# A change to a kernel

A Trainium2 kernel in raw Bass. Each change is traced through the code before it is run; then its result is given, and at the end why.

## The inputs

The reference program's inputs, by name, type and shape:

~~~text
x: float32 [3125, 256]
src: int32 [53125]
dst: int32 [53125]
edge_attr_10: float32 [53125, 10]
edge_attr_4: float32 [53125, 4]
edge_attr_64: float32 [53125, 64]
L0_gnn_W1l: float32 [512, 256]
L0_gnn_b1: float32 [512]
L0_gnn_W1r: float32 [512, 256]
L0_gnn_W2l: float32 [256, 512]
L0_gnn_b2: float32 [256]
L0_gnn_W2r: float32 [256, 512]
L1_gnn_W1: float32 [256, 576]
L1_gnn_b1: float32 [256]
L1_gnn_W2: float32 [256, 256]
L1_gnn_b2: float32 [256]
L1_gnn_W_ih: float32 [768, 256]
L1_gnn_b_ih: float32 [768]
L1_gnn_W_hh: float32 [768, 256]
L1_gnn_b_hh: float32 [768]
L2_gnn_eps: float32 [1]
L2_gnn_W1: float32 [256, 512]
L2_gnn_b1: float32 [512]
L2_gnn_W2: float32 [512, 256]
L2_gnn_b2: float32 [256]
L2_gnn_gamma: float32 [256]
L2_gnn_beta: float32 [256]
L3_gnn_w_00_0: float32 [64, 64]
L3_gnn_w_11_0: float32 [64, 64]
L3_gnn_w_01_1: float32 [64, 64]
L3_gnn_w_10_1: float32 [64, 64]
L3_gnn_fc_w1: float32 [10, 64]
L3_gnn_fc_w2: float32 [64, 1]
~~~

## The kernel

This version passes the check below. Parts that the changes do not touch are left out, as marked.

~~~python
from contextlib import ExitStack
import concourse.bass as bass
from concourse import mybir
F32 = mybir.dt.float32
I32 = mybir.dt.int32
ALU = mybir.AluOpType
ACT = mybir.ActivationFunctionType
AX = mybir.AxisListType
ds = bass.ds
P = 128
N_NODES = 3125
N_EDGES = 53125
D = 256
# ... lines 14 to 16 left out
RAD = 10
NT = -(-N_NODES // P)
NP = NT * P
LAST = N_NODES - (NT - 1) * P
GT = 8
RING = 2 * GT
TURNS = -(-N_EDGES // (P * RING))
ET = TURNS * RING
# ... lines 25 to 27 left out
ROWS = NP + P
# ... lines 29 to 31 left out
NB = 5
NTURNS = NT // NB
TMP = RING * SLOT // NB
GRP = GT * P
EQS = 4
MATRICES = 2 * EQS
# ... lines 38 to 44 stand in the diff
COEF = ALPHA * SILU_NORM / 8.0 / 4.0
PLAIN, GRU, ANG = range(3)
def gnn_program(nc, t_in, out):
    ctx = ExitStack()
    with ctx:
# ... lines 50 to 67 left out
        ident = sb("ident", [P, P])
# ... lines 69 to 80 left out
        rel = sb("rel", [P, ET])
# ... lines 82 to 101 left out
        hT = sb("hT", [P, 2 * NP])
# ... lines 103 to 118 left out
        qwin = sb("qwin", [P, 2, D])
# ... lines 120 to 128 left out
        inv_deg = sb("inv_deg", [P, NT])
        st = sb("st", [P, NB, 6])
        mv = sb("mv", [P, NB, 2])
        std = sb("std", [P, NB])
        rstd = sb("rstd", [P, NB])
        eps = sb("eps", [P, 1])
# ... lines 135 to 141 stand in the diff
        w1c = sb("w1c", [ED, D])
        fc1 = sb("fc1", [2 * RAD, 2 * MUL])
        fc2 = sb("fc2", [2 * MUL, 2])
        silu = z[:, :, :].rearrange("p a b -> p (a b)")[:, 0:GRP]
# ... lines 146 to 151 stand in the diff
            return ring[:, s * SLOT + a:s * SLOT + b]
        def tmp(j, a, b):
            return ring[:, j * TMP + a:j * TMP + b]
# ... lines 155 to 160 left out
        s_local = sem("s_local")
# ... lines 162 to 183 left out
        s_eq_act = sem("s_eq_act")
# ... lines 185 to 219 left out
        s_w = sem("s_w")
        s_wx = sem("s_wx")
        s_lnst, s_lnmv, s_lnrs, s_lnc = (sem(f"s_ln{q}") for q in ("st", "mv", "rs", "c"))
        s_sd = sem("s_sd")
        s_h = sem("s_h")
        s_tr = sem("s_tr")
        s_trc = sem("s_trc")
        s_tr2 = sem("s_tr2")
        s_trc2 = sem("s_trc2")
        s_m1, s_m2, s_m3 = (sem(f"s_m{q}") for q in (1, 2, 3))
        s_a1, s_a2, s_a3 = (sem(f"s_a{q}") for q in (1, 2, 3))
        s_v = [sem(f"s_v{q}") for q in range(8)]
        s_st = [sem(f"s_st{j}") for j in range(NB)]
# ... lines 233 to 235 left out
        s_bn = sem("s_bn")
# ... lines 237 to 239 left out
        def done(q, i, j):
            return NB + NT * q + NB * i + j + 1
        def freed(q, i, j):
            return NT * q + NB * i + j + 1
# ... lines 244 to 247 left out
        def node(i, j, width):
            return ds((NB * i + j) * width, width)
        def hT_at(i, j):
            return hT[:, :].rearrange("p (c n) -> p c n", c=2)[:, :, node(i, j, P)]
# ... lines 252 to 254 left out
        def pair(ap):
            return ap.rearrange("p (c n) -> p c n", c=2)
        def waited(eng):
            eng.sem_inc(s_waited[eng.engine], 1)
        NODE_TURNS = (0, NTURNS)
# ... lines 260 to 264 left out
        def stored(turns):
            return 16 + 16 * turns
# ... lines 267 to 272 left out
        def _(sp):
# ... lines 274 to 419 left out
            def gru_loads():
                for h in range(2):
                    gru_half(0, h)
                with sp.Fori(1, TURNS) as i:
                    for h in range(2):
                        sp.wait_ge(s_geq, RING * i - RING + GT * (h + 1))
                        waited(sp)
# ... lines 427 to 431 left out
                    sp.dma_start(table_gh[ds(i * P - P, P), :], gh_now).then_inc(s_ghst, 16)
# ... lines 433 to 440 left out
            sp.wait_ge(s_ghst, 16 * (NT + 1))
            def load_sums(i):
# ... lines 443 to 461 stand in the diff
            sp.wait_ge(s_m3, done(0, NTURNS - 1, NB - 1))
            sp.dma_start(wt[:, 0:1024], t_in["L2_w1"]).then_inc(s_w, 16)
            sp.dma_start(wt[:, 1024:2048], t_in["L2_w2"]).then_inc(s_w, 16)
# ... lines 465 to 471 stand in the diff
            with sp.Fori(*NODE_TURNS) as i:
                for j in range(NB):
                    sp.wait_ge(s_tr, freed(4, i, j))
                    sp.dma_start(tmp(j, 1280, 1536), table3[node(i, j, P), :]).then_inc(s_hin[j], 16)
            sp.wait_ge(s_a2, done(3, NTURNS - 1, NB - 1))
            sp.dma_start(wt[:, 0:1024], t_in["L3_w"]).then_inc(s_w, 16)
            with sp.Fori(*NODE_TURNS) as i:
                for j in range(NB):
                    sp.wait_ge(s_a2, done(4, i, j))
                    sp.dma_start(table4[node(i, j, P), :], tmp(j, 512, 1024)).then_inc(s_st[j], 16)
# ... lines 482 to 488 left out
            sp.dma_start(out[(NT - 1) * P:N_NODES, :], x[0:LAST, (NT - 1) * D:NT * D]).then_inc(s_end, 16)
            sp.wait_ge(s_end, 16 * (NTURNS + 1))
        @block.gpsimd
        def _(pool):
# ... lines 493 to 583 left out
            with pool.Fori(*NODE_TURNS) as i:
                for c in range(1, CHAINS):
                    for j in range(NB):
# ... lines 587 to 590 left out
                        waited(pool)
                        pool.dma_start(sums_at(j), sums_src[c][node(i, j, P), :],
                                       accum_op=ALU.add).then_inc(s_sums_add[j], 16)
            for j in range(NB):
                pool.wait_ge(s_st[j], stored(NTURNS * 4))
            dst_pass(3)
            for j in range(NB):
                pool.wait_ge(s_st[j], stored(NTURNS * 5))
            dst_pass(4)
        @block.scalar
        def _(act):
            for s in (s_h, s_a1, s_a2, s_a3, s_trc2):
# ... lines 603 to 606 left out
                act.sem_inc(s, 2)
# ... lines 608 to 628 stand in the diff
                act.wait_ge(s_g[v], landed(4, i, general))
                nc.scalar.activation(slot(v, 0, D), slot(v, 0, D), ACT.Copy,
                                     scale=coef_now[:, v // GT, 4 * (v % GT):4 * (v % GT) + 1]).then_inc(s_weigh, 1)
            def radial_hidden(i, h, first_bank):
                act.wait_ge(s_rad_m, group(0, i, h))
                act.wait_ge(s_rad_o, group(0, i, h - 2))
                nc.scalar.activation(silu[:, h * 512:h * 512 + 512], bank[first_bank + h][:, :], ACT.Silu,
                                     scale=RAD ** -0.5).then_inc(s_rad_a, 1)
# ... lines 637 to 643 left out
            def dst_pass(p):
# ... lines 645 to 664 left out
                with act.Else():
# ... lines 666 to 669 left out
                    def one_hot(i, v):
                        act.wait_ge(s_sum, tile(d, i, v - MATRICES))
                        nc.scalar.activation(matrix(v), iota_row[:, 0:P], ACT.Abs, scale=-1.0,
                                             bias=recv_now[:, v // GT, v % GT:v % GT + 1]).then_inc(s_abs, 1)
                        act.wait_ge(s_abs, (RING * i + v) // 2 + 1)
                        nc.scalar.activation(matrix(v), matrix(v), ACT.Relu, scale=-1.0,
                                             bias=ones[:, 0:1]).then_inc(s_eq_act, 1)
# ... lines 677 to 700 left out
            with act.Fori(*NODE_TURNS) as i:
                for j in range(NB):
                    act.wait_ge(s_tr, done(1, i, j))
                    act.wait_ge(s_m1, freed(0, i, j))
                    nc.scalar.copy(extra[:, j * D:j * D + D], bank[j][:, 0:256]).then_inc(s_trc2, 1)
                for j in range(NB):
                    act.wait_ge(s_hsum, done(0, i, j))
                    act.wait_ge(s_m2, freed(0, i, j))
                    act.wait_ge(s_st2[j], 16 + 16 * i)
                    nc.scalar.activation(tmp(j, 1024, 1536), tmp(j, 512, 1024), ACT.Relu).then_inc(s_a1, 1)
                for j in range(NB):
                    act.wait_ge(s_m2, done(0, i, j))
# ... lines 713 to 729 stand in the diff
                nc.scalar.activation(z[:, v % EQS, 0:D], z[:, v % EQS, 0:D], ACT.Relu).then_inc(s_z, 1)
# ... lines 731 to 748 left out
                    nc.scalar.copy(gh_now[:, 2 * D:3 * D], bank[7][:, 0:D]).then_inc(s_ghc, 1)
# ... lines 750 to 756 stand in the diff
                    nc.scalar.copy(tmp(j, 1024, 1280), bank[j][:, 0:256])
                    nc.scalar.copy(cnt_row[0:1, j, :], bank[j][0:1, 256:384]).then_inc(s_trc2, 1)
# ... lines 759 to 764 stand in the diff
                for j in range(NB):
# ... lines 766 to 773 stand in the diff
                    act.wait_ge(s_tr, done(4, i, j))
                    act.wait_ge(s_m1, freed(2, i, j))
                    nc.scalar.copy(tmp(j, 1024, 1280), bank[j][:, 0:256]).then_inc(s_trc2, 1)
                for j in range(NB):
                    act.wait_ge(s_m1, done(2, i, j))
                    for c in range(4):
                        mm = nc.scalar.activation(tmp(j, 512 + c * P, 512 + c * P + P), bank[j][:, c * P:c * P + P],
                                                  ACT.Relu, bias=wb[:, c:c + 1])
                    mm.then_inc(s_a1, 1)
                for j in range(NB):
                    act.wait_ge(s_m2, done(3, i, j))
                    for c in range(2):
                        mm = nc.scalar.activation(hT[:, ds(c * NP + (NB * i + j) * P, P)], bank[j][:, c * P:c * P + P],
                                                  ACT.Identity, bias=wb[:, 4 + c:5 + c])
# ... lines 788 to 811 stand in the diff
            for s in (s_tr, s_tr2, s_m1, s_m2, s_m3):
# ... lines 813 to 818 left out
            def transposes(j, src_at):
                for c in range(2):
                    mm = pe.transpose(bank[j][:, c * P:c * P + P], tmp(j, src_at + c * P, src_at + c * P + P), ident[:, :])
                return mm
            pe.wait_ge(s_grp, 2)
            for c in range(2):
                mm = pe.transpose(bank[7][0:NG, c * P:c * P + P], gmm[:, c, :], ident[:, :])
            mm.then_inc(s_grp_pe, 1)
            pe.wait_ge(s_grp, 6)
            pe.matmul(bank[7][:, 256:256 + 2 * NG], ones[0:NG, :], gdiag[:, :, :].rearrange("p a b -> p (a b)"),
                      start=True, stop=True).then_inc(s_grp_pe, 1)
            with pe.Fori(*NODE_TURNS) as i:
                for j in range(NB):
                    pe.wait_ge(s_h, done(0, i, j))
                    pe.wait_ge(s_trc, freed(0, i, j))
                    transposes(j, 256).then_inc(s_tr, 1)
            pe.wait_ge(s_local, 1)
            local = pe.value_load(local_i[0:1, 0:1], min_val=0, max_val=1)
            def product(p, i, v, to, start, stop, general=False):
                d = DST_PASSES[p]
# ... lines 839 to 842 left out
                if p == 4 and not general and v % 2:
                    pe.wait_ge(s_eq_act, GT * i + v // 2 + 1 + GT)
# ... lines 845 to 1041 left out
            pe.wait_ge(s_w, 16 * 21)
            with pe.Fori(*NODE_TURNS) as i:
                for j in range(NB):
                    pe.wait_ge(s_v[1], done(3, i, j))
                    pe.wait_ge(s_a2, freed(3, i, j))
                    transposes(j, 0).then_inc(s_tr, 1)
# ... lines 1048 to 1054 left out
                for j in range(NB):
                    pe.wait_ge(s_a1, done(2, i, j))
                    for o in range(2):
                        for c in range(4):
                            mm = pe.matmul(bank[j][:, o * P:o * P + P], wt[:, 1024 + c * D + o * P:1024 + c * D + o * P + P],
# ... lines 1060 to 1080 stand in the diff
            V = nc.vector
            V.memset(zero[:, :], 0.0)
            V.memset(ones[:, :], 1.0)
            V.memset(eps[:, :], EPS)
            V.memset(z[:, :, D:AW], 1.0)
            V.memset(outs[:, :, :], 0.0).then_inc(s_const_v, 1)
            for s in (s_lnst, s_lnmv, s_lnc, s_trc, s_hsum, *s_v[1:8]):
# ... lines 1088 to 1095 left out
            V.tensor_scalar(ident[:, :], iota_row[:, 0:P], iota_p[:, 0:1], None, ALU.is_equal)
            V.tensor_scalar(lower[:, :], iota_row[:, 0:P], iota_p[:, 0:1], None, ALU.is_lt).then_inc(s_const_v, 1)
            dve.wait_ge(s_load, LOADS)
# ... lines 1099 to 1104 stand in the diff
            dve.wait_ge(s_grp_pe, 1)
# ... lines 1106 to 1108 left out
            for c in range(2):
                V.tensor_scalar(gdiag[:, c, :], ident[0:NG, 0:NG], gmc[:, c:c + 1], None, ALU.mult).then_inc(s_grp, 1)
# ... lines 1111 to 1114 left out
            V.tensor_scalar(gbp[:, :], gbase[:, 0, :], iota_p[:, 0:1], None, ALU.add).then_inc(s_grp, 1)
            V.tensor_tensor(gwidth[:, :], gbase[:, 1, :], gbase[:, 0, :], ALU.subtract).then_inc(s_grp, 1)
# ... lines 1117 to 1120 left out
            V.tensor_scalar(local_f[:, :], gspan[:, :], float(WIN), None, ALU.is_lt).then_inc(s_grp, 1)
# ... lines 1122 to 1151 stand in the diff
                                ALU.is_equal).then_inc(s_deq, 1)
            def dup_count(q, i, v):
# ... lines 1154 to 1156 left out
                V.tensor_tensor_reduce(eq[:, v % EQS, 3, :], eq[:, v % EQS, 2, :], lower[:, :], 1.0, 0.0,
                                       ALU.mult, ALU.add, dup_col[:, v:v + 1]).then_inc(s_dcnt, 1)
                if v == RING - 1:
                    dve.wait_ge(s_dcnt, tile(q, i, v))
                    V.tensor_copy(dup[:, ds(RING * i, RING)], dup_col[:, :]).then_inc(s_dcol, 1)
            def dup_end(q, before, idx_f, sidx):
                dve.wait_ge(s_dcol, TURNS * (q + 1) + 1)
                V.tensor_scalar(dup[:, :], dup[:, :], 0.5, None, ALU.is_gt).then_inc(s_sidx, 1)
                V.tensor_scalar(spare, idx_f[:, :], -1.0, dump[:, 0:1], ALU.mult, ALU.add).then_inc(s_sidx, 1)
# ... lines 1166 to 1168 left out
                V.tensor_tensor(sidx, spare, idx_f[:, :], ALU.add).then_inc(s_sidx, 1)
                dve.wait_ge(s_sidx, before + 4)
            def duplicates_dst():
                with dve.Fori(*EDGE_TURNS) as i:
                    for h in range(2):
                        dve.wait_ge(s_rows_d[h], 16 * (i + 1))
                        for v in range(GT * h, GT * h + GT):
                            dup_matrix(0, i, v, rows_a, dst_f)
                            dup_count(0, i, v)
                dup_end(0, 0, dst_f, sidx_dst)
            local = dve.value_load(local_i[0:1, 0:1], min_val=0, max_val=1)
            with dve.If(local == 0):
                duplicates_dst()
            with dve.Else():
                V.tensor_tensor(rel[:, :].rearrange("p (g u) -> p g u", u=GT), grouped,
                                gbase[:, 0, :].unsqueeze(2).to_broadcast([P, NG, GT]), ALU.subtract).then_inc(s_sidx, 1)
# ... lines 1185 to 1197 left out
            def indices(p, k, sidx, second, last):
                i, h = k
                if sidx is not None:
                    V.tensor_copy(scatter_idx[:, h, :], sidx[:, ds(RING * i + GT * h, GT)])
                if last:
                    dve.sem_inc(s_gidx, 1)
                    return
                if p == 2:
                    dve.wait_ge(s_zadd, tile(0, i, GT * h - 1))
                elif p < 4:
                    dve.wait_ge(s_sum, tile(DST_PASSES[p], i, GT * h - 1))
                if second:
                    V.tensor_copy(gather_idx2[:, 1 - h, :], dst_i[:, ds(RING * i + GT * h + GT, GT)])
                V.tensor_copy(gather_idx[:, 1 - h, :], src_i[:, ds(RING * i + GT * h + GT, GT)]).then_inc(s_gidx, 1)
            def messages(i, v):
                for m in range(3):
                    for w in range(v, v + 4):
# ... lines 1215 to 1222 left out
                        V.scalar_tensor_tensor(into, part, coef_now[:, w // GT, k:k + 1], into,
                                               ALU.mult, ALU.add).then_inc(s_msg, 1)
            def dst_pass(p):
# ... lines 1226 to 1237 left out
                def extra_group(i, h, first_bank, last=False):
                    if p == 1 and h == 1 and not last:
                        dve.wait_ge(s_r2, i + 1)
                        V.tensor_tensor(x[:, ds(i * D, D)], x[:, ds(i * D, D)], bank[first_bank][:, 0:D], ALU.add
# ... lines 1242 to 1247 stand in the diff
                                      bank[first_bank + 2 + h][:, 0:GT].rearrange("p (u b) -> p u b", b=2)).then_inc(s_rad, 1)
                def receivers(i, h, of):
                    if p == 4:
                        V.tensor_copy(coef_now[:, h, :], coef_f[:, ds((RING * i + GT * h) * 4, GT * 4)]).then_inc(s_coefs, 1)
                    V.tensor_copy(recv_now[:, h, :], of[:, ds(RING * i + GT * h, GT)]).then_inc(s_recv, 1)
                    dve.wait_ge(s_recv, NG * d + 2 * i + h + 1)
                    if p == 4:
                        dve.wait_ge(s_coefs, group(0, i, h))
# ... lines 1256 to 1277 left out
                with dve.Else():
                    dve.wait_ge(s_sidx, 1)
                    def add_window(i, h):
                        low = dve.value_load(glo_i[0:1, ds(2 * i + h, 1)], min_val=0, max_val=NT - 1)
                        dve.wait_ge(s_shifted, group(d, i, h))
                        dve.wait_ge(s_added, group(d, i, h - 1))
                        for b in range(2):
                            at = agg[:, ds((low + b) * AW, w)]
                            mm = V.tensor_tensor(at, at, bank[6 + b][:, 0:w], ALU.add)
                        mm.then_inc(s_added, 1)
# ... lines 1288 to 1297 stand in the diff
                                if p < 4 or v % 2 == 0:
                                    dve.wait_ge(s_sum, tile(d, i, v - MATRICES))
                                    V.tensor_scalar(matrix(v), iota_row[:, 0:P],
                                                    recv_now[:, h, v % GT:v % GT + 1], None, ALU.is_equal).then_inc(s_eq, 1)
# ... lines 1302 to 1310 stand in the diff
                    turn(TURNS - 1, last=True)
# ... lines 1312 to 1314 left out
                if p == 3:
                    dve.wait_ge(s_rad, group(0, TURNS - 1, 1))
                    V.scalar_tensor_tensor(coef[:, :, :], coef[:, :, :], COEF,
                                           radial[:, :].unsqueeze(2).to_broadcast([P, ET, 4]),
# ... lines 1319 to 1326 left out
            for j in range(NB):
                dve.wait_ge(s_st[j], stored(NTURNS))
# ... lines 1329 to 1334 left out
            V.reciprocal(inv_deg[:, :], inv_deg[:, :]).then_inc(s_v[0], 1)
            dve.wait_ge(s_v[0], 1)
            dve.wait_ge(s_w, 16 * 5)
            with dve.Fori(*NODE_TURNS) as i:
                for j in range(NB):
                    dve.wait_ge(s_tr, freed(1, i, j))
                    V.tensor_scalar(tmp(j, 0, 256), agg[:, ds((NB * i + j) * AW, D)], inv_deg[:, ds(NB * i + j, 1)], None,
                                    ALU.mult).then_inc(s_v[1], 1)
                for j in range(NB):
                    dve.wait_ge(s_hin[j], 16 * (i + 1))
                    dve.wait_ge(s_m1, done(0, i, j))
                    V.tensor_tensor(tmp(j, 512, 1024), tmp(j, 512, 1024), bank[j][:, :], ALU.add).then_inc(s_hsum, 1)
            for j in range(NB):
                dve.wait_ge(s_st[j], stored(NTURNS * 2))
                dve.wait_ge(s_st2[j], 16 + 16 * NTURNS)
            make_ready(1)
# ... lines 1351 to 1373 stand in the diff
            make_ready(2)
# ... lines 1375 to 1416 left out
            with dve.Fori(*NODE_TURNS) as i:
# ... lines 1418 to 1421 left out
                for j in range(NB):
                    dve.wait_ge(s_a2, done(2, i, j))
                    V.tensor_tensor(extra[:, j * D:j * D + D], extra[:, j * D:j * D + D], tmp(j, 512, 768),
                                    ALU.mult).then_inc(s_v[2], 1)
                for j in range(NB):
                    dve.wait_ge(s_v[2], done(2, i, j))
                    dve.wait_ge(s_m3, done(0, i, j))
                    V.tensor_tensor(extra[:, j * D:j * D + D], extra[:, j * D:j * D + D], bank[j][:, 0:256],
                                    ALU.add).then_inc(s_v[3], 1)
                for j in range(NB):
                    dve.wait_ge(s_a3, done(0, i, j))
                    V.tensor_tensor(h1_at(j), h1_at(j), tmp(j, 256, 512), ALU.subtract).then_inc(s_v[6], 1)
                for j in range(NB):
                    V.tensor_tensor(x[:, node(i, j, D)], x[:, node(i, j, D)], tmp(j, 256, 512), ALU.add)
                    dve.wait_ge(s_v[6], done(0, i, j))
                    V.tensor_tensor(h1_at(j), h1_at(j), tmp(j, 768, 1024), ALU.mult).then_inc(s_v[7], 1)
                for j in range(NB):
                    dve.wait_ge(s_v[7], done(0, i, j))
                    V.tensor_tensor(x[:, node(i, j, D)], x[:, node(i, j, D)], h1_at(j), ALU.add).then_inc(s_v[5], 1)
                def first(j):
                    dve.wait_ge(s_v[5], done(0, i, j))
                ln(2, i, first)
# ... lines 1444 to 1465 stand in the diff
            mm.then_inc(s_bn, 1)
            dve.wait_ge(s_bn, 3)
            dve.wait_ge(s_bnsd, 1)
            V.reciprocal(bncol[:, 0, :], bncol[:, 2, :]).then_inc(s_bn, 1)
            dve.wait_ge(s_bn, 4)
            V.tensor_tensor(bncol[:, 1, :], bncol[:, 0, :], wb[:, 6:8], ALU.mult).then_inc(s_bn, 1)
            dve.wait_ge(s_bn, 5)
            dve.wait_ge(s_w, 16 * 22)
            for c in range(2):
# ... lines 1475 to 1493 stand in the diff
            dst_pass(4)
            dve.wait_ge(s_phase, 5)
            for c in range(NTURNS):
                to = x[:, c * NB * D:(c + 1) * NB * D].rearrange("p (k d) -> p k d", d=D)
                of = agg[:, c * NB * AW:(c + 1) * NB * AW].rearrange("p (k w) -> p k w", w=AW)
                V.tensor_tensor(to[:, :, 0:MUL], to[:, :, 0:MUL], of[:, :, 0:MUL], ALU.add)
                for m in range(3):
                    vec = to[:, :, MUL + m:D:3]
                    mm = V.tensor_tensor(vec, vec, of[:, :, MUL + m * MUL:2 * MUL + m * MUL], ALU.add)
                mm.then_inc(s_fin, 1)
def kernel(**inputs):
# ... lines 1505 to 1507 left out
    def get(name):
        return np.asarray(inputs[name])
# ... lines 1510 to 1515 left out
    def column(b):
        return np.ascontiguousarray(b.reshape(-1, P).T)
# ... lines 1518 to 1530 left out
    arrays = {
# ... lines 1532 to 1547 left out
        "L1_b1": get("L1_gnn_b1").reshape(1, D),
        "L1_w2": chunks(get("L1_gnn_W2").T),
        "L1_b2": get("L1_gnn_b2").reshape(1, D),
        "L1_wih": chunks(get("L1_gnn_W_ih").T),
        "L1_whh": chunks(get("L1_gnn_W_hh").T),
        "L1_b_ih": get("L1_gnn_b_ih").reshape(1, 3 * D),
        "L1_b_hh": get("L1_gnn_b_hh").reshape(1, 3 * D),
        "L2_w1": chunks(get("L2_gnn_W1")),
        "L2_w2": chunks(get("L2_gnn_W2")),
# ... lines 1557 to 1563 stand in the diff
        "fc_w2": twice(get("L3_gnn_fc_w2")),
    }
    nc = bacc.Bacc("TRN2", target_bir_lowering=False, num_devices=1)
    t_in = {}
    for name, a in arrays.items():
        t_in[name] = nc.dram_tensor(f"in_{name}", a.shape, mybir.dt.from_np(a.dtype), kind="ExternalInput").ap()
    out = nc.dram_tensor("out", (N_NODES, D), F32, kind="ExternalOutput").ap()
# ... lines 1571 to 1573 left out
~~~

## The check

Each version is built for the chip and then run in the instruction-level simulator with its race detector on. The run must end, and the outputs must be finite and agree with the reference within bounds. A version can fail by a data race, a semaphore race, a deadlock, NaN or inf, wrong values, a read of memory that it has not written, or a refusal by the build. The simulator fills memory that was never written with NaN and refuses most reads of bytes that still belong to an earlier tile.

## Change 1, to the kernel above

~~~diff
--- before.py
+++ after.py
@@ -38,7 +38,7 @@
 CHAINS = 4
 OUTS = 8
 ZEROS = 4
-BNC = 125
+BNC = N_NODES // NT
 EPS = 1e-5
 SILU_NORM = 1.679177
 ALPHA = (2.0 * MUL) ** -0.5
@@ -135,7 +135,7 @@
         cnt_row = sb("cnt_row", [1, NB, P])
         wt = sb("wt", [P, 4096])
         wb = sb("wb", [P, 272])
-        bnst = qwin[:, :, :].rearrange("p a b -> p (a b)")[:, 0:12 * (N_NODES // BNC)].rearrange(
+        bnst = qwin[:, :, :].rearrange("p a b -> p (a b)")[:, 0:12 * NT].rearrange(
             "p (c b s) -> p c b s", c=2, s=6)
         bnmv = sb("bnmv", [P, 2, 2])
         bncol = sb("bncol", [P, 3, 2])
@@ -146,6 +146,8 @@
         recv_now = sb("recv_now", [P, 2, GT])
         coef_now = sb("coef_now", [P, 2, 4 * GT])
         bank = [ctx.enter_context(nc.psum_tensor(f"bank{b}", [P, 512], F32)) for b in range(8)]
+        def output_at(j):
+            return bank[5 + j // 2][:, j % 2 * D:j % 2 * D + D]
         def matrix(v):
             return eq[:, v % EQS, v // EQS % 2, :]
         def slot(s, a, b):
@@ -443,19 +445,22 @@
                 for j in range(NB):
                     sp.wait_ge(s_tr, freed(3, i, j))
                     sp.dma_start(sums_at(j), sums_src[0][node(i, j, P), :]).then_inc(s_sums_in[j], 16)
-            def gru_phase(i, last=False):
+            def load_h(i):
                 for j in range(NB):
                     sp.wait_ge(s_v[5], freed(0, i, j))
                     sp.dma_start(tmp(j, 512, 1024), table_gh[node(i, j, P), 0:2 * D]).then_inc(s_hin[j], 16)
                     sp.dma_start(extra[:, j * D:j * D + D], table_gh[node(i, j, P), 2 * D:3 * D]).then_inc(s_hin[j], 16)
                     sp.dma_start(h1_at(j), table_h1[node(i, j, P), :]).then_inc(s_hin[j], 16)
+            def gru_phase(i, last=False):
                 if not last:
                     load_sums(i + 1)
+                    load_h(i + 1)
                 for j in range(NB):
                     sp.wait_ge(s_h, done(2, i, j))
                     sp.dma_start(table3[node(i, j, P), :], tmp(j, 256, 512)).then_inc(s_st[j], 16)
             load_sums(0)
             sp.wait_ge(s_phase, 3)
+            load_h(0)
             with sp.Fori(0, NTURNS - 1) as i:
                 gru_phase(i)
             gru_phase(NTURNS - 1, last=True)
@@ -465,7 +470,7 @@
             sp.dma_start(wb[:, 0:4], t_in["L2_b1"]).then_inc(s_w, 16)
             sp.dma_start(wb[:, 4:6], t_in["L2_b2"]).then_inc(s_w, 16)
             sp.dma_start(wb[:, 6:8], t_in["L2_gamma"]).then_inc(s_w, 16)
-            sp.dma_start(wb[:, 8:10], t_in["L2_beta"]).then_inc(s_w, 16)
+            sp.dma_start(wb[:, 16:16 + D], t_in["L2_beta"].to_broadcast([P, D])).then_inc(s_w, 16)
             sp.dma_start(wb[:, 10:11], t_in["L2_eps"].to_broadcast([P, 1])).then_inc(s_w, 16)
             dst_pass(3)
             sp.wait_ge(s_phase, 4)
@@ -608,21 +613,22 @@
             for s in (s_ghc, s_uc):
                 act.sem_inc(s, 1)
             act.sem_inc(s_eq_act, GT)
-            def ln_out(q, i, j, store, users=()):
-                if j == 0:
-                    act.wait_ge(s_lnmv, done(q, i, NB - 1))
-                    nc.scalar.activation(std[:, :], mv[:, :, 1], ACT.Sqrt, bias=eps[:, 0:1]).then_inc(s_sd, 1)
-                    act.wait_ge(s_lnrs, NTURNS * q + i + 1)
-                act.wait_ge(s_lnc, done(q, i, j))
-                if store:
-                    act.wait_ge(s_st[j], stored(store[0] + i))
-                for s, n in users:
-                    act.wait_ge(s, n)
-                nc.scalar.activation(tmp(j, 256, 512), tmp(j, 0, 256), ACT.Copy,
-                                     scale=rstd[:, j:j + 1]).then_inc(s_h, 1)
+            def deviations(q, i):
+                act.wait_ge(s_lnmv, done(q, i, NB - 1))
+                nc.scalar.activation(std[:, :], mv[:, :, 1], ACT.Sqrt, bias=eps[:, 0:1]).then_inc(s_sd, 1)
+            def normed(q, i, store=None, users=()):
+                act.wait_ge(s_lnrs, NTURNS * q + i + 1)
+                for j in range(NB):
+                    act.wait_ge(s_lnc, done(q, i, j))
+                    if store is not None:
+                        act.wait_ge(s_st[j], stored(store + i))
+                    for sem_, q_ in users:
+                        act.wait_ge(sem_, freed(q_, i, j))
+                    nc.scalar.activation(tmp(j, 256, 512), tmp(j, 0, 256), ACT.Copy,
+                                         scale=rstd[:, j:j + 1]).then_inc(s_h, 1)
             with act.Fori(*NODE_TURNS) as i:
-                for j in range(NB):
-                    ln_out(0, i, j, (0,), [(s_tr, freed(0, i, j))])
+                deviations(0, i)
+                normed(0, i, 0, [(s_tr, 0)])
             act.wait_ge(s_local, 1)
             local = act.value_load(local_i[0:1, 0:1], min_val=0, max_val=1)
             def weigh(i, v, general):
@@ -713,17 +719,22 @@
                     act.wait_ge(s_st[j], stored(NTURNS + i))
                     nc.scalar.copy(tmp(j, 256, 512), bank[j][:, 0:256]).then_inc(s_a2, 1)
             dst_pass(1)
-            with act.Fori(*NODE_TURNS) as i:
-                for j in range(NB):
-                    ln_out(1, i, j, (2 * NTURNS,), [(s_tr, freed(2, i, j))])
+            def edge_tables(i, last=False):
+                normed(1, i, 2 * NTURNS, [(s_tr, 2)])
                 for j in range(NB):
                     act.wait_ge(s_tr, done(2, i, j))
                     act.wait_ge(s_m2, freed(1, i, j))
                     nc.scalar.copy(tmp(j, 1024, 1280), bank[j][:, 0:256]).then_inc(s_trc2, 1)
+                if not last:
+                    deviations(1, i + 1)
                 for j in range(NB):
                     act.wait_ge(s_m2, done(1, i, j))
                     act.wait_ge(s_st2[j], 16 + 16 * NTURNS + 32 * i)
                     nc.scalar.copy(tmp(j, 512, 768), bank[j][:, 0:256]).then_inc(s_a2, 1)
+            deviations(1, 0)
+            with act.Fori(0, NTURNS - 1) as i:
+                edge_tables(i)
+            edge_tables(NTURNS - 1, last=True)
             act.wait_ge(s_ready, 3)
             def relu(i, v):
                 act.wait_ge(s_zadd, tile(0, i, v))
@@ -750,7 +761,7 @@
             with act.Fori(0, NT) as i:
                 gru_edges(i)
             gru_edges(NT, products=False)
-            with act.Fori(*NODE_TURNS) as i:
+            def gru_phase(i, first=False):
                 for j in range(NB):
                     act.wait_ge(s_tr, done(3, i, j))
                     act.wait_ge(s_m3, freed(0, i, j))
@@ -759,6 +770,9 @@
                 for j in range(NB):
                     act.wait_ge(s_m1, done(1, i, j))
                     nc.scalar.copy(tmp(j, 1024, 1280), bank[j][:, 0:256]).then_inc(s_a1, 1)
+                if not first:
+                    deviations(2, i - 1)
+                    normed(2, i - 1)
                 for j in range(NB):
                     act.wait_ge(s_v[1], done(2, i, j))
                     nc.scalar.activation(tmp(j, 512, 1024), tmp(j, 512, 1024), ACT.Sigmoid).then_inc(s_a2, 1)
@@ -766,8 +780,11 @@
                     act.wait_ge(s_v[3], done(0, i, j))
                     act.wait_ge(s_st[j], stored(3 * NTURNS + i))
                     nc.scalar.activation(tmp(j, 256, 512), extra[:, j * D:j * D + D], ACT.Tanh).then_inc(s_a3, 1)
-                for j in range(NB):
-                    ln_out(2, i, j, None)
+            gru_phase(0, first=True)
+            with act.Fori(1, NTURNS) as i:
+                gru_phase(i)
+            deviations(2, NTURNS - 1)
+            normed(2, NTURNS - 1)
             dst_pass(3)
             with act.Fori(*NODE_TURNS) as i:
                 for j in range(NB):
@@ -788,24 +805,22 @@
                     mm.then_inc(s_a2, 1)
             act.wait_ge(s_bn, 3)
             nc.scalar.activation(bncol[:, 2, :], bnmv[:, :, 1], ACT.Sqrt, bias=eps[:, 0:1]).then_inc(s_bnsd, 1)
-            with act.Fori(*NODE_TURNS) as i:
-                for j in range(NB):
-                    act.wait_ge(s_v[1], done(4, i, j))
-                    act.wait_ge(s_st[j], stored(4 * NTURNS + i))
-                    for c in range(2):
-                        mm = nc.scalar.activation(tmp(j, 512 + c * P, 512 + c * P + P), tmp(j, 1024 + c * P, 1024 + c * P + P),
-                                                  ACT.Identity, bias=wb[:, 8 + c:9 + c])
-                    mm.then_inc(s_a1, 1)
-                for j in range(NB):
-                    ln_out(3, i, j, None, [(s_tr2, freed(0, i, j))])
+            def message_tables(i, last=False):
+                normed(3, i, None, [(s_tr2, 0)])
                 for j in range(NB):
                     act.wait_ge(s_tr2, done(0, i, j))
                     act.wait_ge(s_m2, freed(4, i, j))
                     nc.scalar.copy(tmp(j, 1280, 1536), bank[j][:, 0:256]).then_inc(s_trc2, 1)
+                if not last:
+                    deviations(3, i + 1)
                 for j in range(NB):
                     act.wait_ge(s_m2, done(4, i, j))
                     act.wait_ge(s_st[j], stored(4 * NTURNS + i))
                     nc.scalar.copy(tmp(j, 512, 1024), bank[j][:, :]).then_inc(s_a2, 1)
+            deviations(3, 0)
+            with act.Fori(0, NTURNS - 1) as i:
+                message_tables(i)
+            message_tables(NTURNS - 1, last=True)
             dst_pass(4)
         @block.tensor
         def _(pe):
@@ -1060,21 +1075,31 @@
                                            tmp(j, 512 + c * P, 512 + c * P + P), start=(c == 0), stop=(c == 3))
                     mm.then_inc(s_m2, 1)
             pe.wait_ge(s_wx, 2)
-            with pe.Fori(*NODE_TURNS) as i:
-                for j in range(NB):
-                    pe.wait_ge(s_a1, done(3, i, j))
+            def turn_output(i):
+                for j in range(NB):
+                    pe.wait_ge(s_v[1], done(4, i, j))
+                    pe.wait_ge(s_v[2], freed(1, i, NB - 1))
+                    for c in range(2):
+                        mm = pe.transpose(output_at(j)[:, c * P:c * P + P],
+                                          tmp(j, 1024 + c * P, 1024 + c * P + P), ident[:, :])
+                    mm.then_inc(s_tr, 1)
+            def message_tables(i, last=False):
+                for j in range(NB):
+                    pe.wait_ge(s_h, done(3, i, j))
                     pe.wait_ge(s_a2, freed(4, i, j))
-                    transposes(j, 512).then_inc(s_tr, 1)
-                for j in range(NB):
-                    pe.wait_ge(s_h, done(3, i, j))
-                    pe.wait_ge(s_v[2], done(3, i, j))
                     transposes(j, 256).then_inc(s_tr2, 1)
+                if not last:
+                    turn_output(i + 1)
                 for j in range(NB):
                     pe.wait_ge(s_trc2, done(4, i, j))
                     for c in range(2):
                         mm = pe.matmul(bank[j][:, :], tmp(j, 1280 + c * P, 1280 + c * P + P),
                                        wt[:, c * 512:c * 512 + 512], start=(c == 0), stop=(c == 1))
                     mm.then_inc(s_m2, 1)
+            turn_output(0)
+            with pe.Fori(0, NTURNS - 1) as i:
+                message_tables(i)
+            message_tables(NTURNS - 1, last=True)
             dst_pass(4)
         @block.vector
         def _(dve):
@@ -1099,6 +1124,33 @@
             V.tensor_copy(src_f[:, :], src_i[:, :])
             V.tensor_copy(dst_f[:, :], dst_i[:, :]).then_inc(s_cast, 1)
             dve.wait_ge(s_cast, 1)
+            def ln(q, i, first=None):
+                for j in range(NB):
+                    if first:
+                        first(j)
+                        waited(dve)
+                    V.bn_stats(st[:, j, :], x[:, node(i, j, D)]).then_inc(s_lnst, 1)
+                dve.wait_ge(s_lnst, done(q, i, NB - 1))
+                waited(dve)
+                for j in range(NB):
+                    V.bn_aggr(mv[:, j, :], st[:, j, :]).then_inc(s_lnmv, 1)
+                for j in range(NB):
+                    dve.wait_ge(s_lnmv, done(q, i, j))
+                    dve.wait_ge(s_h, freed(q, i, j))
+                    V.tensor_scalar(tmp(j, 0, 256), x[:, node(i, j, D)], mv[:, j, 0:1], 0.0,
+                                    ALU.subtract, ALU.max).then_inc(s_lnc, 1)
+                dve.wait_ge(s_sd, NTURNS * q + i + 1)
+                V.reciprocal(rstd[:, :], std[:, :]).then_inc(s_lnrs, 1)
+            for j in range(NB):
+                dve.wait_ge(s_st[j], 16)
+            def keep_transposed(i):
+                for j in range(NB):
+                    dve.wait_ge(s_tr, done(0, i, j))
+                    V.tensor_copy(hT_at(i, j), pair(bank[j][:, 0:256])).then_inc(s_trc, 1)
+            ln(0, 0)
+            with dve.Fori(0, NTURNS - 1) as i:
+                ln(0, i + 1)
+                keep_transposed(i)
             grouped = dst_f[:, :].rearrange("p (g u) -> p g u", u=GT)
             V.tensor_reduce(gmm[:, 0, :], grouped, AX.X, ALU.min).then_inc(s_grp, 1)
             V.tensor_reduce(gmm[:, 1, :], grouped, AX.X, ALU.max).then_inc(s_grp, 1)
@@ -1122,30 +1174,7 @@
             V.scalar_tensor_tensor(goff[:, :], glo_i[:, :], -float(P), gbp[:, :], ALU.mult, ALU.add).then_inc(s_grp, 1)
             dve.wait_ge(s_grp, 13)
             V.tensor_copy(local_i[:, :], local_f[:, :]).then_inc(s_local, 1)
-            def ln(q, i, first=None):
-                for j in range(NB):
-                    if first:
-                        first(j)
-                        waited(dve)
-                    V.bn_stats(st[:, j, :], x[:, node(i, j, D)]).then_inc(s_lnst, 1)
-                dve.wait_ge(s_lnst, done(q, i, NB - 1))
-                waited(dve)
-                for j in range(NB):
-                    V.bn_aggr(mv[:, j, :], st[:, j, :]).then_inc(s_lnmv, 1)
-                for j in range(NB):
-                    dve.wait_ge(s_lnmv, done(q, i, j))
-                    dve.wait_ge(s_h, freed(q, i, j))
-                    V.tensor_scalar(tmp(j, 0, 256), x[:, node(i, j, D)], mv[:, j, 0:1], 0.0,
-                                    ALU.subtract, ALU.max).then_inc(s_lnc, 1)
-                dve.wait_ge(s_sd, NTURNS * q + i + 1)
-                V.reciprocal(rstd[:, :], std[:, :]).then_inc(s_lnrs, 1)
-            for j in range(NB):
-                dve.wait_ge(s_st[j], 16)
-            with dve.Fori(*NODE_TURNS) as i:
-                ln(0, i)
-                for j in range(NB):
-                    dve.wait_ge(s_tr, done(0, i, j))
-                    V.tensor_copy(hT_at(i, j), pair(bank[j][:, 0:256])).then_inc(s_trc, 1)
+            keep_transposed(NTURNS - 1)
             def dup_matrix(q, i, v, rows, idx_f):
                 dve.wait_ge(s_dcnt, tile(q, i, v - EQS))
                 V.tensor_scalar(eq[:, v % EQS, 2, :], rows[:, v * P:v * P + P], idx_f[:, ds(RING * i + v, 1)], None,
@@ -1242,6 +1271,8 @@
                                         ).then_inc(s_v[2], 1)
                         dve.wait_ge(s_v[2], NB + i + 1)
                         V.tensor_tensor(x[:, ds(i * D, D)], x[:, ds(i * D, D)], wb[:, 0:256], ALU.add).then_inc(s_v[4], 1)
+                    if p == 3 and h == 1 and not last:
+                        V.tensor_tensor(x[:, ds(i * D, D)], x[:, ds(i * D, D)], wb[:, 16:16 + D], ALU.add).then_inc(s_v[4], 1)
                     if p == 3:
                         dve.wait_ge(s_rad_o, group(0, i, h))
                         V.tensor_copy(radial[:, ds(RING * i + GT * h, GT)].rearrange("p (b u) -> p u b", b=2),
@@ -1288,10 +1319,9 @@
                     def turn(i, first=False, last=False):
                         for h in range(2):
                             g = 2 * i + h
-                            indices(p, (i, h), None, False, last and h == 1)
-                            if p == 4:
-                                dve.wait_ge(s_eq_act, GT * i + GT // 2 * (h + 1))
-                            receivers(i, h, rel)
+                            if p < 4:
+                                indices(p, (i, h), None, False, last and h == 1)
+                                receivers(i, h, rel)
                             V.tensor_scalar(shift[:, h, :], iota_row[:, :], goff[:, ds(g, 1)], None,
                                             ALU.is_equal).then_inc(s_shift, 1)
                             for v in range(GT * h, GT * h + GT):
@@ -1302,9 +1332,17 @@
                                 extra_tile(i, v, False)
                                 if p == 4 and v % 4 == 3:
                                     messages(i, v - 3)
+                                if p == 4 and v % GT == 3 and not (last and h == 1):
+                                    dve.wait_ge(s_eq_act, GT * i + GT // 2 * (h + 2))
+                                    receivers(i + h, 1 - h, rel)
+                            if p == 4 and not (last and h == 1):
+                                indices(p, (i + h, 1 - h), None, False, last and h == 0)
                             if not (first and h == 0):
                                 add_window(i, h - 1)
                             extra_group(i, h, 0, last)
+                    if p == 4:
+                        indices(p, (0, 0), None, False, False)
+                        receivers(0, 0, rel)
                     turn(0, first=True)
                     with dve.Fori(1, TURNS - 1) as i:
                         turn(i)
@@ -1351,23 +1389,28 @@
             dst_pass(1)
             dve.wait_ge(s_phase, 2)
             dve.wait_ge(s_w, 16 * 7)
-            with dve.Fori(*NODE_TURNS) as i:
-                def aggregate(j):
+            def second_norm(i):
+                for j in range(NB):
                     k = NB * i + j
                     V.scalar_tensor_tensor(x[:, node(i, j, D)], agg[:, ds(k * AW, D)], inv_deg[:, ds(k, 1)],
                                            x[:, node(i, j, D)], ALU.mult, ALU.add).then_inc(s_v[1], 1)
-                for j in range(NB):
-                    aggregate(j)
                 def first(j):
                     dve.wait_ge(s_v[1], done(1, i, j))
                 ln(1, i, first)
+            def edge_tables(i, last=False):
                 for j in range(NB):
                     dve.wait_ge(s_trc2, done(1, i, j))
                     V.tensor_copy(hT_at(i, j), pair(bank[j][:, 0:256])).then_inc(s_trc, 1)
+                if not last:
+                    second_norm(i + 1)
                 for j in range(NB):
                     dve.wait_ge(s_a2, done(1, i, j))
                     dve.wait_ge(s_st2[j], 16 + 16 * NTURNS + 32 * i)
                     V.tensor_tensor(tmp(j, 768, 1024), bank[j][:, 256:512], wb[:, 0:256], ALU.add).then_inc(s_v[2], 1)
+            second_norm(0)
+            with dve.Fori(0, NTURNS - 1) as i:
+                edge_tables(i)
+            edge_tables(NTURNS - 1, last=True)
             for j in range(NB):
                 dve.wait_ge(s_st[j], stored(NTURNS * 3))
                 dve.wait_ge(s_st2[j], 16 + 48 * NTURNS)
@@ -1444,22 +1487,31 @@
             for j in range(NB):
                 dve.wait_ge(s_st[j], stored(NTURNS * 4))
             make_ready(3)
+            dve.wait_ge(s_w, 16 * 21)
             dst_pass(3)
             dve.wait_ge(s_phase, 4)
             dve.wait_ge(s_w, 16 * 21)
             V.tensor_scalar(wb[:, 10:11], wb[:, 10:11], 1.0, None, ALU.add).then_inc(s_bn, 1)
             dve.wait_ge(s_bn, 1)
-            with dve.Fori(*NODE_TURNS) as i:
+            def mix(i):
                 for j in range(NB):
                     dve.wait_ge(s_hin[j], 16 * (4 * NTURNS + i + 1))
                     dve.wait_ge(s_tr, freed(4, i, j))
                     V.scalar_tensor_tensor(tmp(j, 0, 256), tmp(j, 1280, 1536), wb[:, 10:11], agg[:, ds((NB * i + j) * AW, D)],
                                            ALU.mult, ALU.add).then_inc(s_v[1], 1)
-            dve.wait_ge(s_a2, done(3, NTURNS - 1, NB - 1))
-            for c in range(2):
-                for b in range(N_NODES // BNC):
-                    mm = V.bn_stats(bnst[:, c, b, :], hT[:, c * NP + b * BNC:c * NP + (b + 1) * BNC])
-            mm.then_inc(s_bn, 1)
+            def statistics(i):
+                dve.wait_ge(s_a2, done(3, i, NB - 1))
+                waited(dve)
+                for c in range(2):
+                    for b in range(NB):
+                        mm = V.bn_stats(bnst[:, c, ds(NB * i + b, 1), :].rearrange("p b s -> p (b s)"),
+                                        hT[:, ds(c * NP + (NB * i + b) * BNC, BNC)])
+                return mm
+            mix(0)
+            with dve.Fori(1, NTURNS) as i:
+                mix(i)
+                statistics(i - 1)
+            statistics(NTURNS - 1).then_inc(s_bn, 1)
             dve.wait_ge(s_bn, 2)
             for c in range(2):
                 mm = V.bn_aggr(bnmv[:, c, :], bnst[:, c, :, :].rearrange("p b s -> p (b s)"))
@@ -1475,19 +1527,26 @@
                 mm = V.tensor_scalar(wt[:, c * 512 + D:c * 512 + D + 3 * MUL], wt[:, c * 512 + D:c * 512 + D + 3 * MUL],
                                      3.0 ** -0.5, None, ALU.mult)
             mm.then_inc(s_wx, 1)
-            with dve.Fori(*NODE_TURNS) as i:
-                for j in range(NB):
-                    dve.wait_ge(s_a1, freed(3, i, j))
+            def batch_norm(i):
+                for j in range(NB):
+                    dve.wait_ge(s_tr, freed(5, i, j))
                     for c in range(2):
                         mm = V.tensor_scalar(tmp(j, 1024 + c * P, 1024 + c * P + P), hT[:, ds(c * NP + (NB * i + j) * P, P)],
                                              bnmv[:, c, 0:1], bncol[:, 1, c:c + 1], ALU.subtract, ALU.mult)
                     mm.then_inc(s_v[1], 1)
-                for j in range(NB):
-                    dve.wait_ge(s_tr, done(5, i, j))
-                    V.tensor_tensor(x[:, node(i, j, D)], x[:, node(i, j, D)], bank[j][:, 0:256], ALU.add).then_inc(s_v[2], 1)
+            def fourth_norm(i):
+                dve.wait_ge(s_tr, done(5, i, NB - 1))
+                for j in range(NB):
+                    V.tensor_tensor(x[:, node(i, j, D)], x[:, node(i, j, D)], output_at(j), ALU.add).then_inc(s_v[2], 1)
                 def first(j):
                     dve.wait_ge(s_v[2], done(3, i, j))
                 ln(3, i, first)
+            dve.wait_ge(s_v[4], done(1, NTURNS - 1, NB - 1))
+            batch_norm(0)
+            with dve.Fori(0, NTURNS - 1) as i:
+                fourth_norm(i)
+                batch_norm(i + 1)
+            fourth_norm(NTURNS - 1)
             for j in range(NB):
                 dve.wait_ge(s_st[j], stored(NTURNS * 5))
             make_ready(4)
@@ -1557,7 +1616,7 @@
         "L2_b1": column(get("L2_gnn_b1")),
         "L2_b2": column(get("L2_gnn_b2")),
         "L2_gamma": column(get("L2_gnn_gamma")),
-        "L2_beta": column(get("L2_gnn_beta")),
+        "L2_beta": get("L2_gnn_beta").reshape(1, D),
         "L2_eps": get("L2_gnn_eps").reshape(1, 1),
         "L3_w": chunks(w4),
         "fc_w1": twice(get("L3_gnn_fc_w1")),
~~~

### Trace

1. Hunks in order.
 - BNC becomes `N_NODES // NT`; `bnst` is sized `12 * NT` over `qwin`.
 - `output_at(j)` names halves of banks 5 to 7.
 - SP: `load_h` is split out of `gru_phase` and prefetched one turn ahead; beta is loaded into `wb[:, 16:272]`.
 - ScalarE: `ln_out` becomes `deviations` and `normed`; the phases `edge_tables`, `gru_phase` and `message_tables` are pipelined; the beta bias is dropped.
 - TensorE: `turn_output` writes `output_at`, pipelined with `message_tables`.
 - VectorE: `ln`, `keep_transposed` and the first layer-norm loop move ahead of the `grouped` reductions; the beta add moves into pass 3; pass 4 `turn` is reordered; `second_norm`, `mix`/`statistics` and `batch_norm`/`fourth_norm` are pipelined.
 - Host: `L2_beta` becomes a row of D.

2. Constants. NT = ceil(3125/128) = 25, so BNC = 3125 // 25 = 125, as before. `bnst` takes 12*25 = 300 of the 512 columns of `qwin`. `wb` has 272 columns and 16 + 256 = 272. `output_at(4)` is `bank[7][:, 0:256]`; each output takes half a bank. All of these fit.

3. First layer norm on VectorE, new order. After `dve.wait_ge(s_cast, 1)` come the `s_st[j]` waits for 16, then `ln(0, 0)`, then `with dve.Fori(0, NTURNS - 1) as i: ln(0, i + 1); keep_transposed(i)`. Only after that loop come `V.tensor_reduce(gmm[:, 0, :], ...).then_inc(s_grp, 1)` and the same for `gmm[:, 1, :]`. Does anything inside the loop depend on these reductions?

4. `ln(0, 0)`. `bn_stats` and `bn_aggr` give s_lnst and s_lnmv; the subtraction gives s_lnc; VectorE waits `s_sd >= 1`. ScalarE `deviations(0, 0)` waits s_lnmv for done(0,0,4) = 5+5 = 10, writes `std` and gives s_sd. No use of s_grp; VectorE passes and gives s_lnrs.

5. `normed(0, 0, 0, [(s_tr, 0)])` on ScalarE waits s_tr for freed(0,0,j) = j+1, at most 5. The starting increments in the left-out lines cover that, since done() adds NB for them. It raises s_h to done(0,0,j) = 6 to 10.

6. `ln(0, 1)`. VectorE waits s_h for freed(0,1,j) = 6 to 10, which step 5 gives. ScalarE's `deviations(0, 1)` follows `normed(0, 0)` and gives the second s_sd. VectorE gets through and enters `keep_transposed(0)`.

7. `keep_transposed(0)`: `dve.wait_ge(s_tr, done(0, i, j))` with i = j = 0 needs 5 + 0 + 0 + 0 + 1 = 6. The sixth unit must come from the first `transposes(j, 256).then_inc(s_tr, 1)` on TensorE. Can TensorE reach it?

8. TensorE's order. Before its first node loop stand `pe.wait_ge(s_grp, 2)`, two transposes of `gmm` into bank 7 giving `s_grp_pe`, then `pe.wait_ge(s_grp, 6)` and the matmul of `gdiag`. Only then comes `with pe.Fori(*NODE_TURNS)`, whose body waits s_h and s_trc and transposes. Is that order altered by the diff? The ScalarE hunk at 788 goes from 24 to 22 lines and shifts 788 to 805 (+17), leaving +15; the next hunk is 1060 to 1075, also +15. So nothing between them changed, and the two s_grp waits still precede the loop.

9. Who raises s_grp to 2? The printed producers are VectorE instructions: the two `tensor_reduce` into `gmm`, then `gdiag`, `gbp`, `gwidth`, `local_f`, `goff`. All stand after `dve.wait_ge(s_grp_pe, 1)` or are the reductions themselves, and all now follow the loop. Could a left-out line raise it early? The wait for 2 exists to order the transposes behind the two writes of `gmm`, and the two printed reductions give exactly those two units. No printed line gives s_grp a starting value. Even with `s_grp >= 2` met, `pe.wait_ge(s_grp, 6)` waits for `gdiag`, which lies after the loop in VectorE's order.

10. The cycle is therefore closed: VectorE in trip 0 waits s_tr >= 6; TensorE waits s_grp >= 2 before any transpose that counts in s_tr; VectorE gives s_grp after its loop. The architecture page of the Trainium skill states that each engine has its own instruction stream and program counter and synchronises only by semaphores; the PSUM page calls the VectorE queue strict FIFO, so later reductions cannot overtake the wait. ScalarE goes on to `normed(0, 1)`, where s_tr for freed(0,1,0) = 6 also stays unmet. In the old order the reductions came first, so TensorE was released before the loop.

11. Other places: the `turn_output` guard. `pe.wait_ge(s_v[2], freed(1, i, NB - 1))` asks only 25 + 5i + 5, at most 50, when s_v[2] has already passed 75; it orders nothing. Does turn i+1 overwrite banks 5 to 7 while VectorE reads turn i? In `message_tables(i)` TensorE first waits s_h for done(3, i, j) for all j; s_h comes after s_lnc, which VectorE gives after `first(j)` waited for s_v[2] done(3, i, j). The reads are over by then, so this closes.

12. `statistics(i - 1)`. Blocks of 125 reach column 625*i at most, while s_a2 done(3, i-1, 4) covers 640*i columns. In the last call 3125 of 3200. s_bn gets one unit from the last `bn_stats`, so `wait_ge(s_bn, 2)` still counts right.

13. The added `dve.wait_ge(s_v[4], done(1, NTURNS - 1, NB - 1))` needs 5 + 25 + 20 + 4 + 1 = 55: 5 to start, 25 in pass 1 and 25 from the new beta add in pass 3. It matches.

14. GRU prefetch. `load_h(i + 1)` waits s_v[5] for freed(0, i+1, j), which is done(0, i, j), the last read of `h1_at`. ScalarE's `deviations(2, i - 1)` now follows s_m1 of turn i; whether TensorE can reach that while VectorE waits in `ln(2, i - 1)` rests on left-out lines, so this stays open.

15. Weighing. The first-phase cycle of steps 7 to 10 holds on every schedule, comes before any pass over edges, and precedes every other suspicion. The run is expected to stop with VectorE on s_tr, TensorE on s_grp and ScalarE on s_tr.

Verdict before the run: it deadlocks (chance of passing: 3 in 100).

### Result

The version deadlocked.

~~~text
DeadlockException: Deadlock detected!
simulate(): machine quiescent with 14 timeline(s) still parked — deadlock:
  Core 0: PE waits for DVE, DVE waits for PE.
  The program has branches, so an instruction said to be still to come may never run.
  Core 0: PE is stuck at I-7693 (Matmult, kernel.py:840): s_grp (Sem104) is 0 and must be >= 2. DVE I-11254 (TensorReduce, kernel.py:1155) would add 1, but comes 16 instructions after I-17700, where DVE is stuck; 12 more instructions would add to it.
  Core 0: DVE is stuck at I-17700 (FusedRegOps, just before kernel.py:1149): s_tr (Sem205) is 5 and must be >= 6. PE I-7711 (Matmult, kernel.py:836) would add 1, but comes 8 instructions after I-7693, where PE is stuck; 34 more instructions would add to it.
  Core 0: SP is stuck at I-17407 (FusedRegOps, just before kernel.py:293): s_h (Sem204) is 10 and must be >= 11. ACT I-5389 (Activation, kernel.py:627) adds 1 on each pass of its loop, and ACT is stuck in that loop at I-5389; 34 more instructions would add to it.
  Core 0: PL is stuck at I-1438 (TensorLoad, kernel.py:564): s_local (Sem106) is 0 and must be >= 1. DVE I-11275 (TensorCopy, kernel.py:1176) would add 1, but come
~~~

## Trying a fix

Steps 7 to 10 already found this fault: DVE has `s_tr` at 5 and needs 6, while PE has `s_grp` at 0 and needs 2. The DVE line belongs to `keep_transposed(0)`, the PE line to `pe.wait_ge(s_grp, 2)`. PE has to take up the order VectorE now has: node loop first, group work afterwards.

~~~diff
--- before.py
+++ after.py
@@ -836,4 +836,9 @@
                     mm = pe.transpose(bank[j][:, c * P:c * P + P], tmp(j, src_at + c * P, src_at + c * P + P), ident[:, :])
                 return mm
+            with pe.Fori(*NODE_TURNS) as i:
+                for j in range(NB):
+                    pe.wait_ge(s_h, done(0, i, j))
+                    pe.wait_ge(s_trc, freed(0, i, j))
+                    transposes(j, 256).then_inc(s_tr, 1)
             pe.wait_ge(s_grp, 2)
             for c in range(2):
@@ -843,9 +848,4 @@
             pe.matmul(bank[7][:, 256:256 + 2 * NG], ones[0:NG, :], gdiag[:, :, :].rearrange("p a b -> p (a b)"),
                       start=True, stop=True).then_inc(s_grp_pe, 1)
-            with pe.Fori(*NODE_TURNS) as i:
-                for j in range(NB):
-                    pe.wait_ge(s_h, done(0, i, j))
-                    pe.wait_ge(s_trc, freed(0, i, j))
-                    transposes(j, 256).then_inc(s_tr, 1)
             pe.wait_ge(s_local, 1)
             local = pe.value_load(local_i[0:1, 0:1], min_val=0, max_val=1)
~~~

The last transpose of the node loop needs `s_trc` at 25: 5 to start with and 20 from `keep_transposed` of turns 0 to 3, all inside VectorE's loop. TensorE therefore finishes without `s_grp` and then serves the group work, in bank 7, which the node loop leaves alone. The waits and their counts stay. The main risk is a second fault in the later pipelined phases, above all the GRU prefetch, which rests partly on left-out lines. Chance of passing: 72 in 100.

The patched version failed with a data race.

~~~text
RaceCondition: Single-core race (core 0)
READ(local_i) without proper synchronization with prior op WRITE(local_i) which is DVE instruction #124, but this READ is only synchronized with DVE instructions through #123.
Prior Instruction I-11275 : DVE TensorCopy wait:S[s_grp]>=13 out=[dt.int32@local_i_set:[[1, 128], [1, 1]]] in=[dt.float32@local_f_set:[[1, 128], [1, 1]]]  update:S[s_local]++1
Current Instruction I-11287 : DVE TensorLoad out=[R[DVE_tmp_load_local_i_11286]] in=[dt.int32@local_i_set:[[1, 1], [1, 1]]] 
~~~

### A second try, on top of the first

The first fault is gone: all 13 units of `s_grp` arrive. Another one, which it hid, now shows. DVE instruction #124 is the `tensor_copy` into `local_i` that gives `s_local`; VectorE's own `dve.value_load(local_i...)` is ordered only behind #123, since the last wait, `s_grp` at 13, precedes the copy. In the kernel before the change a layer-norm loop stood between copy and load, and its chain through ScalarE and TensorE back to VectorE ordered them. The change moved that loop ahead of the copy and left `keep_transposed(NTURNS - 1)`, whose `s_tr` waits count transposes fed by earlier VectorE work. The load needs a wait of its own on `s_local`, as ScalarE and TensorE have. Placed at the load, it leaves the copies into `hT` ahead of it free, and it also orders the earlier index writes, `glo_i` included.

~~~diff
--- before.py
+++ after.py
@@ -1206,4 +1206,5 @@
                             dup_count(0, i, v)
                 dup_end(0, 0, dst_f, sidx_dst)
+            dve.wait_ge(s_local, 1)
             local = dve.value_load(local_i[0:1, 0:1], min_val=0, max_val=1)
             with dve.If(local == 0):
~~~

`s_local` gets its single unit from the copy that is already issued before this wait, and that copy needs only `s_grp` at 13, so the wait orders the load without closing a cycle. No count changes. The later `glo_i` loads in `add_window` are covered as well. What remains is the risk of a further ordering that the old loop gave silently, or a fault in the pipelined later phases, which neither run has reached yet. Chance of passing: 73 in 100.

The patched version passed the check.

The run confirms the two edits together; the wait on `s_local` was not run without the reordering, and the patched version was not run on a chip. The patch cures both faults. VectorE now also waits for its copy. The first try's starting 5 of `s_trc` rests on left-out lines; that the node loop ran through agrees with it. Of "the last wait, `s_grp` at 13": it is the last before the copy; `dve.wait_ge(s_tr, done(0, i, j))` in `keep_transposed(NTURNS - 1)` follows the copy, but does not order it.

## Why change 1 failed

Two in-order streams must meet opposed waits in a consistent order. The rule comes from the code, and the first message confirms it; before the change the reductions stood ahead of the layer-norm loop. The Trainium skill's hang page lists unsatisfiable waits, so a chip would hang too (not run).

The second rule comes from the race message: a load on the engine that wrote the value needs an explicit drain, or a wait that shows the write complete, either on the write's own increment or on one of work ordered after the write, as in the old layer-norm loop.

The trace in hindsight. Steps 7 to 10 decided it, and the first message bears them out.

The trace missed one place. With the layer-norm loop moved, only `keep_transposed(NTURNS - 1)` stands between `V.tensor_copy(local_i[:, :], local_f[:, :])` and VectorE's own `value_load` of `local_i`, and its s_tr waits do not show that the copy has landed. The second run reported this race once the deadlock was gone.

The starting values in steps 5, 7 and 13 rest on left-out lines. The first message confirms the starting 5 of s_tr. Step 9's doubt about an early s_grp increment is settled by its value 0. Step 14 stayed open; the patched version keeps those GRU lines and ran to its end in the simulator, so they do not deadlock there. Steps 11 to 13 were not reached by the version that deadlocked.

To carry over. When a block with cross-engine waits is moved ahead of increments on one engine, walk the partner engine's unchanged order and check that it can reach the awaited increment without needing one that now comes after the block. Check also which writes and reads the block's waits had ordered at its old place.
